# A change to a kernel

A Trainium2 kernel in raw Bass. Each change is traced through the code before it is run; then its result is given, and at the end why.

## The inputs

The reference program's inputs, by name, type and shape:

~~~text
L0_attn_x: float32 [8, 512, 128]
L0_attn_Wq: float32 [128, 128]
L0_attn_bq: float32 [128]
L0_attn_Wk: float32 [128, 128]
L0_attn_bk: float32 [128]
L0_attn_Wv: float32 [128, 128]
L0_attn_bv: float32 [128]
L0_attn_Wo: float32 [128, 128]
L0_attn_bo: float32 [128]
L0_ffn_W1: float32 [8, 128, 512]
L0_ffn_b1: float32 [8, 512]
L0_ffn_W2: float32 [8, 512, 128]
L0_ffn_b2: float32 [8, 128]
L0_ffn_Wr: float32 [128, 8]
L0_ffn_br: float32 [8]
L1_attn_Wq: float32 [128, 128]
L1_attn_Wk: float32 [128, 128]
L1_attn_Wv: float32 [128, 128]
L1_attn_Wo: float32 [128, 128]
L1_ffn_router_w: float32 [16, 128]
L1_ffn_router_b: float32 [16]
L1_ffn_w1: float32 [16, 128, 512]
L1_ffn_b1: float32 [16, 512]
L1_ffn_w2: float32 [16, 512, 128]
L1_ffn_b2: float32 [16, 128]
~~~

## The kernel

This version passes the check below. Parts that the changes do not touch are left out, as marked.

~~~python
from contextlib import ExitStack
import concourse.bass as bass
import numpy as np
from concourse import mybir
ALU = mybir.AluOpType
ACT = mybir.ActivationFunctionType
F32 = mybir.dt.float32
BF16 = mybir.dt.bfloat16
I32 = mybir.dt.int32
U32 = mybir.dt.uint32
AX_X = mybir.AxisListType.X
P = 128
D = 128
BATCHES, SEQ = 8, 512
TOKENS = BATCHES * SEQ
NT = TOKENS // P
GT = SEQ // P
NG = NT // GT
HEADS = 16
HD = D // HEADS
DFF = 512
FC = DFF // P
LN_EPS = 1e-5
ROOT_GUESS = float(0x5f3759df)
CAPACITY = -(-5 * TOKENS * 2 // (4 * 16))
E0, S0 = 8, 1
E1, S1 = 16, CAPACITY // P
MAIN, SHORT = 3, S1 - 3
MOE = [dict(E=E0, S=S0, tiles=TOKENS * 2 // (S0 * P) + E0 - 1), dict(E=E1, S=MAIN, tiles=2 * E1)]
assert CAPACITY == S1 * P and NG * E1 == P
PAIRS = 2 * TOKENS
REGION = 2 * TOKENS
PADDING = float(2 ** 20)
SPARE = MOE[0]["tiles"] * S0 * P - PAIRS
# ... lines 35 to 42 stand in the diff
PRODUCTS = PARTS * PARTS
QK_ROWS = PRODUCTS * HD
STACK = 96
M_ROW = QK_ROWS
HALF = 64
GROUPS = NG * 4
# ... lines 49 to 55 left out
LATE = 16
XCHUNKS = NG
# ... lines 58 to 63 stand in the diff
FRONTS = 4
ROOTS = NG - 2
KNOWN = 4
SOON = 25
LEAD = 4
# ... lines 69 to 78 stand in the diff
                    ("region", E1), ("spare", BLOCKS), ("segrow", NG * E0 + 1), ("segplace0", NG * E0), ("segplace1", NG * E0),
                    ("tile", 1), ("tilerow", 1), ("blockmask", D), ("headmask", HEADS),
                    ("rope_c", SEQ), ("rope_s", SEQ)]:
        out[name] = (at, n)
        at += n
    return out, at
# ... lines 85 to 117 left out
def weight_layout():
    at, out = 0, {}
# ... lines 120 to 123 left out
def build(nc, x_in, cst_in, w_in, ex0_in, ex1_in, out):
# ... lines 125 to 127 left out
    with ctx:
        def sb(name, shape, dt=F32):
            return ctx.enter_context(nc.sbuf_tensor(name, shape, dt))
        def sem(name):
            return ctx.enter_context(nc.semaphore(name))
# ... lines 133 to 136 left out
        LN = sb("LN", [P, 12, NT])
        MEAN, RSTD = LN[:, 0, :], LN[:, 1, :]
# ... lines 139 to 142 left out
        PS = ctx.enter_context(nc.psum_tensor("PS", [P, 8 * 512], F32))
        def bank(n, a=0, b=512):
            return PS[:, 512 * n + a:512 * n + b]
# ... lines 146 to 151 left out
        ident = cst("ident")
        arena = sb("arena", [P, ARENA])
# ... lines 154 to 170 left out
        cv = Carver()
# ... lines 172 to 184 left out
        SEG = cv([E0 + NG * E0 + 1])
# ... lines 186 to 188 left out
        TS = cv([1], I32)
        CNT = cv([E0], I32)
        ET0 = cv([1], I32)
        TS0 = cv([1], I32)
        FULL = cv([E0])
        TAKEN = cv([E0])
        XRB = cv([2, 2, GT, ROW])
        RKB = cv([2, GT * E0])
        shared = cv.at
        XR = cv([2, NT, ROW])
        assert cv.at == RING_AT
        WE = cv([RING, WROW])
# ... lines 201 to 206 stand in the diff
        LOWER = cv([E1, E1])
        behind = cv.at
        assert behind == BEHIND_AT
        cv = Carver()
        cv.at = shared
        QS = cv([QK_RING, 4, SEQ], BF16)
# ... lines 213 to 224 stand in the diff
        AT = cv([SEQ])
        assert cv.at == SPLIT_AT
        QF = cv([2, SEQ])
        QT = cv([2, SEQ])
        QR = cv([2, SEQ])
        QP = cv([PARTS, 2, SEQ], BF16)
        cv = Carver()
        cv.at = behind
# ... lines 233 to 244 left out
        FILL = sb("FILL", [P, S1, ROW])
        ones_bf = sb("ones_bf", [P, P], BF16)
        before_bf = sb("before_bf", [P, P], BF16)
        BUFS = [nc.dram_tensor("dispatched0", (E0 * REGION + SPARE, ROW), F32).ap(),
                nc.dram_tensor("dispatched1", (E1 * REGION, ROW), F32).ap(),
                nc.dram_tensor("dispatched2", (E1 * REGION, ROW), F32).ap()]
        YK = nc.dram_tensor("expert_out", (PAIRS + BLOCKS * P, D), F32).ap()
        QKD = nc.dram_tensor("qk_products", (BATCHES, 2, PRODUCTS, P, SEQ), BF16).ap()
        s_rows = [sem(f"rows_in{c}") for c in range(max(XCHUNKS, XRING))]
# ... lines 254 to 266 left out
        s_counts, s_tiles, s_tails = sem("counts_done"), sem("tiles_ready"), sem("tails_cleared")
        s_sum1, s_counts1, s_late = sem("last_choices_summed"), sem("late_counts_done"), sem("late_tiles_ready")
# ... lines 269 to 275 stand in the diff
        s_y, s_yc = sem("y_done"), sem("y_copied")
        s_yo = [sem(f"y_scattered{r}") for r in range(BLOCKS // S0 // PAIR)]
# ... lines 278 to 297 left out
        s_m, s_mr = sem("max_scores_done"), sem("max_done")
# ... lines 299 to 315 left out
        def ffn_of(L):
            return sum(k in (FFN0, FFN1) for k in SUBLAYERS[:L])
        FFNS = [k for k in SUBLAYERS if k in (FFN0, FFN1)]
        def moe_of(f):
            return MOE[0 if FFNS[f] == FFN0 else 1]
        def first_kind(f):
# ... lines 322 to 344 stand in the diff
            return sum(16 * size(f, tau) for tau in range(n) if sign_of(f, tau) == r)
        def shared_by(f):
            return PAIR if moe_of(f)["E"] == E0 else 1
        def sign_of(f, tau):
            return tau % out_ring(f) // shared_by(f)
        def out_ring(f):
            return BLOCKS // moe_of(f)["S"]
        def size(f, tau):
            return SHORT if moe_of(f)["E"] == E1 and tau >= E1 else moe_of(f)["S"]
# ... lines 354 to 365 left out
        def hidden_chunk(S, q):
            return bank(q, 0, S * P)
        def under_attention(L):
            return L > 0 and SUBLAYERS[L - 1] == ATTN
# ... lines 370 to 380 left out
            return min(MOE[0]["tiles"], ((b + 1) * GT * P * 2 + E0 * (S0 * P - 1)) // (S0 * P))
# ... lines 382 to 385 left out
        def begin(L):
            return early_tiles(L) if under_attention(L) else 0
        def outputs_of(L, b):
            return max(tiles_to(b), early_tiles(L) + E0 - 1 if early_tiles(L) else 0)
        def start_of(L, b):
            if b >= NG - 2:
                return MOE[0]["tiles"] + 1 + 4 * (b - NG + 2)
            if carries(L):
                return max(tiles_to(b) + 8 + b, early_tiles(L) + E0 + 6 + 4 * b)
            return max(tiles_to(b) + 12, early_tiles(L) + E0 + 10 + 4 * b)
# ... lines 396 to 399 left out
        def early_starting(L, c):
            return [b for b in range(combined_within(L)) if start_of(L, b) == c]
# ... lines 402 to 414 left out
            whole = min(moe_of(f)["tiles"], -(-n // shared_by(f)) * shared_by(f))
# ... lines 416 to 432 left out
        def _(sp):
            xs, n = x_in.rearrange("(t p) d -> p t d", p=P), NT // XCHUNKS
            for c in range(XCHUNKS):
                sp.dma_start(X[:, n * c:n * c + n, :], xs[:, n * c:n * c + n, :]).then_inc(s_rows[c], 16)
# ... lines 437 to 442 left out
            def clear_experts(buf, e, s_done):
                sp.dma_start(buf[e * REGION:e * REGION + CAPACITY, :].rearrange("(p r) c -> p r c", p=P),
# ... lines 445 to 451 stand in the diff
            sp.wait_ge(s_fill0, 1)
            for a in range(SPARE_AT, SPARE_AT + SPARE, S0 * P):
                sp.dma_start(BUFS[0][a:a + S0 * P, :].rearrange("(p r) c -> p r c", p=P),
                             FILL[:, 0:S0, :]).then_inc(s_cleared, 16)
# ... lines 456 to 458 left out
            def store_keys(b, n):
                sp.dma_start(QKD[b, 1, PARTS * n:PARTS * n + PARTS].rearrange("a r t -> r a t"),
                             QP[:, n, 1, :].unsqueeze(1).to_broadcast((P, PARTS, SEQ))).then_inc(s_qd, 16)
# ... lines 462 to 468 left out
            def load_stacks(G):
                b, g, r, z = G // 4, G % 4, G % QK_RING, G % HI_RING
                q, k = [QKD[b, w].rearrange("a (d h) t -> (a d) (h t)", h=HEADS) for w in range(2)]
                own = slice(4 * g * SEQ, 4 * (g + 1) * SEQ)
                upper = slice((4 * g + 2) * SEQ, 4 * (g + 1) * SEQ)
                if G >= HI_RING:
                    sp.wait_ge(s_m, 8 * (G - HI_RING) + 8)
                if G >= QK_RING:
                    sp.wait_ge(s_e, 16 * (G - QK_RING) + 16)
                sp.dma_start(QS[0:QK_ROWS, r].rearrange("r h t -> r (h t)"), q[:, own]).then_inc(s_st[r], 16)
                sp.dma_start(KS[0:QK_ROWS, r].rearrange("r h t -> r (h t)"), k[:, own]).then_inc(s_st[r], 16)
                sp.dma_start(QH[HALF:P, z].rearrange("r h t -> r (h t)"), q[0:HALF, upper]).then_inc(s_hi_in[z], 16)
                sp.dma_start(KH[HALF:P, z].rearrange("r h t -> r (h t)"), k[0:HALF, upper]).then_inc(s_hi_in[z], 16)
# ... lines 482 to 511 stand in the diff
                    for u in range(2):
                        sp.wait_ge(s_batch[u], 16 * 2 * GT * ((KNOWN + 1 - u) // 2))
# ... lines 514 to 528 stand in the diff
                        sp.wait_ge(s_batch[u], 16 * 2 * GT * (NG // 2))
                else:
# ... lines 531 to 542 stand in the diff
                    first_stacks()
# ... lines 544 to 552 left out
            def sixteen(L):
                f = ffn_of(L)
                T0, tiles = TILES0[f], MOE[1]["tiles"]
# ... lines 556 to 568 left out
                def rows_in(tau):
                    if tau < tiles:
                        r, S_ = tau % XRING, size(f, tau)
                        sp.dma_start(XP[:, r, 0:S_, :], buf[bass.ds(row_of(tau), S_ * P), :]
                                     .rearrange("(j p) c -> p j c", p=P)).then_inc(s_rows[r], 16)
                def expert_in(tau):
                    sp.dma_start(WE[:, tau % RING, :], ex1_in[bass.ds(expert_of(tau), 1)].rearrange("o p n -> p (o n)"))\
                      .then_inc(s_we[tau % RING], 16)
# ... lines 577 to 581 left out
                for tau in range(RING, tiles):
                    sp.wait_ge(s_yc, T0 + tau - (RING - 1))
# ... lines 584 to 588 left out
            def attention(L):
                def max_rows(G):
                    r = G % QK_RING
                    sp.wait_ge(s_nmt, G + 1)
                    rows = QS[M_ROW:M_ROW + 2, r].rearrange("o h (a t) -> o (h a) t", t=P)
                    for n in range(BLOCKS32):
                        sp.dma_start(rows[:, :, 32 * n:32 * n + 32], NMT[32 * n:32 * n + 32, :]).then_inc(s_nmi[r], 16)
# ... lines 596 to 600 left out
                for G in range(-1, GROUPS):
                    b, g = G // 4, G % 4
                    if HI_RING <= G + 3 < GROUPS:
# ... lines 604 to 606 left out
                    if 0 <= G + 1 < GROUPS:
                        max_rows(G + 1)
                    if 0 <= G < E1:
                        clear_experts(BUFS[2], G, s_cleared2)
                    if g == 0 and batch(b + 1):
# ... lines 612 to 619 stand in the diff
                elif kind == FFN1:
                    sixteen(L)
                elif kind == ATTN:
# ... lines 623 to 625 left out
        def _(pool):
            nc.gpsimd.memset(FILL[:, :, 0:D], 0.0).then_inc(s_zero, 1)
            chain = Chain(pool, s_pool_chain)
            pool.wait_ge(s_zero, 1)
            pool.memset(FILL[:, :, D:D + 1], PADDING).then_inc(s_fill0, 1)
# ... lines 631 to 636 left out
            def moe(L):
                f = ffn_of(L)
                m, T0 = moe_of(f), TILES0[ffn_of(L)]
                S, tiles = m["S"], m["tiles"]
# ... lines 641 to 647 left out
                def scatter(tau):
                    r, at = sign_of(f, tau), tau % out_ring(f) * S
                    pool.wait_ge(s_id, T0 + tau + 1)
                    pool.wait_ge(s_yc, T0 + tau + 1)
                    pool.nop(nofuse=True)
                    for s in range(at, at + size(f, tau)):
                        pool.indirect_dma_start(YK, bass.IndirectOffsetOnAxis(ap=ID[:, s:s + 1], axis=0),
                                                YS[:, s, :], None).then_inc(s_yo[r], 16)
# ... lines 656 to 750 left out
            def route_rows(L, r):
                u, t0 = r % 2, r * GT
                cols = slice(t0, t0 + GT)
                rows = XRB[:, u]
# ... lines 755 to 762 left out
                pool.tensor_copy(rows[:, 1, :, 0:D], rows[:, 0, :, 0:D]).then_inc(s_row, 1)
            def route_send(L, r, step=None):
# ... lines 765 to 774 left out
                if r == KNOWN - 1:
                    more.then_inc(s_known, 1)
                    pool.wait_ge(s_known, first_kind(f) + 1)
# ... lines 778 to 789 left out
            def send_rows(L, r, step=None):
                u, t0, n = r % 2, r * GT, NG * ffn_of(L) + r + 1
                rows = XRB[:, u]
                pool.wait_ge(s_slot, n)
                pool.wait_ge(s_row, n)
                for j in range(GT):
                    for k in range(2):
                        if step is not None:
                            pool.wait_ge(s_mr, min(2 * (step + 2 * j + k) + 8 * AHEAD, 8 * GROUPS))
                        pool.indirect_dma_start(BUFS[0], bass.IndirectOffsetOnAxis(ap=SLOT[:, k, t0 + j:t0 + j + 1], axis=0),
                                                rows[:, k, j, :], None).then_inc(s_batch[u], 16)
# ... lines 801 to 808 left out
        def _(act):
# ... lines 810 to 821 left out
            def front_single(b):
# ... lines 823 to 825 left out
                for j in range(GT):
                    t = b * GT + j
                    ins = act.activation(XS[:, b % 2, j, :], X[:, t, :], ACT.Identity,
                                         bias=LN[:, 8, t:t + 1], scale=RSTD[:, t:t + 1])
                ins.then_inc(s_l1x, 1)
            def scale_rows(b, z):
                act.wait_ge(s_fn, z + b + 1)
                for j in range(GT):
                    t = b * GT + j
                    ins = act.activation(XR[:, 0, t, 0:D], X[:, t, :], ACT.Identity,
                                         bias=LN[:, 8, t:t + 1], scale=RSTD[:, t:t + 1])
# ... lines 837 to 841 left out
            def route(L):
# ... lines 843 to 847 left out
                for b in range(NG):
                    scale_rows(b, 0)
# ... lines 850 to 863 stand in the diff
            def clear_tails(f):
                act.wait_ge(s_fill0, 1)
                act.wait_ge(s_tiles, first_kind(f) + 1)
                for e in range(E0 // 2, E0):
                    end = act.value_load(CNT[0:1, e:e + 1], min_val=e * REGION, max_val=e * REGION + TOKENS)
                    act.dma_start(BUFS[0][bass.ds(end, S0 * P), :].rearrange("(p r) c -> p r c", p=P),
                                  FILL[:, 0:S0, :]).then_inc(s_tails, 16)
            def moe(L):
                f = ffn_of(L)
                m = moe_of(f)
# ... lines 874 to 883 stand in the diff
                    act.wait_ge(s_ft, NG + b + 1)
                    act.activation(XT[:, b % 2, :], bank(7), ACT.Copy).then_inc(s_fc, 1)
                def first_rows():
                    act.wait_ge(s_d0, 1)
                    for j in range(GT):
                        ins = act.activation(XS[:, 0, j, :], X[:, j, :], ACT.Identity,
                                             bias=LN[:, 8, j:j + 1], scale=RSTD[:, j:j + 1])
# ... lines 891 to 935 left out
            def attention(L):
# ... lines 937 to 949 left out
                def ranks(r, n=7):
                    act.wait_ge(s_rank, NG * ffn_of(L + 1) + r + 1)
# ... lines 952 to 956 left out
                def last_rows():
                    rows = XRB[:, (NG - 1) % 2]
                    act.wait_ge(s_xs2, NG)
                    act.activation(rows[:, 1, :, 0:D], rows[:, 0, :, 0:D], ACT.Copy).then_inc(s_row, 1)
# ... lines 961 to 1002 left out
                for G in range(4 - EARLY, GROUPS + 1):
                    for j in range(4):
                        step(G, j)
                f, r = ffn_of(L + 1), NG - 1
                ranks(NG - 2, 2)
                out_rows(r)
                last_deviation()
# ... lines 1010 to 1015 stand in the diff
                for tau in range(4, BEGUN):
                    tile_gelus(f, tau)
            def linear(L):
                f = ffn_of(L + 1)
                def centre(rows, b, s, s_mid, n):
                    act.wait_ge(s, n)
                    for j in range(GT):
                        t = b * GT + j
                        ins = act.activation(rows[:, j, 0:D], X[:, t, :], ACT.Identity, bias=LN[:, 8, t:t + 1])
                    ins.then_inc(s_mid, 1)
                def scale(rows, b, s_mid, s_in, s_out, n):
# ... lines 1027 to 1131 left out
        def _(pe):
# ... lines 1133 to 1144 left out
            def count_first(L, out):
                pe.wait_ge(s_known, first_kind(ffn_of(L)) + 1)
# ... lines 1147 to 1183 left out
            def count_all(f, out):
                pe.wait_ge(s_sum, first_kind(f) + 1)
                pe.matmul(out.rearrange("p (a b) -> p a b", b=E0), ones_bf[:, :],
                          SUM[:, 1:NG + 1, 0:E0], start=True, stop=True).then_inc(s_counts, 1)
            def tile_turn(f, tau):
                T0, r, S = TILES0[f], tau % XRING, size(f, tau)
                pe.wait_ge(s_rows[r], 16 * row_loads(f, tau))
                if tau > 0:
                    pe.wait_ge(s_xpc, T0 + tau)
                for s in range(S):
                    mm = pe.transpose(bank(4, P * s, P * s + P), XP[:, r, s, 0:D], ident)
# ... lines 1195 to 1215 stand in the diff
                pe.wait_ge(s_g, tau * FC + (T0 * FC + FC))
                if tau > 0:
# ... lines 1218 to 1224 stand in the diff
                f = ffn_of(L)
                m = moe_of(f)
                E, S, tiles = m["E"], m["S"], m["tiles"]
                if L == 0:
                    route(L)
                if S == S0:
                    if not under_attention(L):
                        count_all(f, bank(6, 0, NG * E))
                    pe.wait_ge(s_tiles, first_kind(f) + 1)
# ... lines 1234 to 1238 left out
                def turn(tau):
                    tile_turn(f, tau)
# ... lines 1241 to 1291 left out
                def find(tau):
                    if E == E0 and tau < tiles:
                        find_expert(f, tau, early_tiles(L))
# ... lines 1295 to 1307 stand in the diff
                    if c < tiles:
# ... lines 1309 to 1333 left out
            def attention(L):
# ... lines 1335 to 1356 left out
                def maxima(G, j, w):
# ... lines 1358 to 1363 left out
                    pe.matmul(bank(2 * w + 1), QH[HALF:P, z, head, P * a:P * a + P], KH[HALF:P, z, head, :],
                              start=True, stop=True).then_inc(s_m, 1)
# ... lines 1366 to 1397 left out
                fr = ffn_of(L + 1)
# ... lines 1399 to 1411 left out
                def step(G, j, read):
# ... lines 1413 to 1419 left out
                    if j == 0 and G == GROUPS:
                        pe.wait_ge(s_mr, 8 * GROUPS)
# ... lines 1422 to 1426 left out
                    if j == 1 and G == GROUPS - 1:
                        pe.wait_ge(s_mr, 8 * GROUPS)
# ... lines 1429 to 1487 left out
                turn_values(GROUPS // 2 - 1)
                pe.wait_ge(s_td, GROUPS // 2)
# ... lines 1490 to 1492 left out
                pe.wait_ge(s_soon, first_kind(fr) + 1)
                find_expert(fr, 0, BEGUN)
                tile_turn(fr, 0)
                pe.wait_ge(s_od, NG)
                turn_rows(r)
                tile_turn(fr, 1)
# ... lines 1499 to 1512 stand in the diff
            def linear(L):
                f = ffn_of(L + 1)
                def turn_front(b):
# ... lines 1516 to 1520 left out
                    for j in range(GT):
                        mm = pe.transpose(bank(0, P * j, P * j + P), XS[:, b % 2, j, :], ident)
# ... lines 1523 to 1617 left out
        def _(dve):
# ... lines 1619 to 1697 left out
            def ids():
                for k in range(2):
                    dve.tensor_scalar(XR[:, k, :, D], cst("tokid"), float(k * TOKENS), None, ALU.add).then_inc(s_dve, 1)
# ... lines 1701 to 1711 left out
            def rope(b, n):
# ... lines 1713 to 1718 left out
                to, bias, turn = ((QF, "bq", rc), (QT, "bqr", rs), (QF, "bk", rc), (QT, "bkr", rs))[n]
# ... lines 1720 to 1733 left out
            def ceilings(counts, n):
                for part in (SEG[:, E0 + n:E0 + n + 1], SW[:, 1, n:n + 1]):
                    dve.memset(part, 0.0).then_inc(s_dve, 1)
# ... lines 1737 to 1747 left out
            def rows_and_experts(f, n, experts, rows, done):
# ... lines 1749 to 1760 left out
                dve.tensor_tensor(rows, SC[:, 2:3], cst("tilerow"), ALU.add).then_inc(done, 1)
            def first_table(f, counts, early):
                n = KNOWN * E0
                each = SEG[:, E0:E0 + n].rearrange("p (b e) -> p b e", e=E0)
                dve.wait_ge(s_soon_counts, first_kind(f) + 1)
# ... lines 1766 to 1779 left out
            def main_counts(f, counts, begun):
                n = NG * E0
                each = SEG[:, E0:E0 + n].rearrange("p (b e) -> p b e", e=E0)
                dve.wait_ge(s_counts, first_kind(f) + 1)
# ... lines 1784 to 1789 left out
                dve.tensor_tensor(CNT[:, :], counts[:, n - E0:n], cst("region")[:, 0:E0], ALU.add).then_inc(s_dve, 1)
# ... lines 1791 to 1798 left out
            def route(L):
                E = E0
                def stats_of(b):
                    dve.wait_ge(s_rows[b], 16)
# ... lines 1803 to 1810 left out
                dve.tensor_copy(before_bf[:, :], cst("before"))
# ... lines 1812 to 1821 left out
                for b in range(NG):
# ... lines 1823 to 1843 left out
                    if b == KNOWN:
                        first_table(0, bank(7, 0, KNOWN * E), SOON)
                dve.wait_ge(s_rope_in, 16)
                dve.wait_ge(s_wt, 16)
# ... lines 1848 to 1858 stand in the diff
                    dve.wait_ge(s_yo[r], scattered(f, r, tau) + scattered0(f, r))
                dve.tensor_tensor(ID[:, own], XP[:, tau % XRING, 0:S, D], cst("spare")[:, own],
# ... lines 1861 to 1867 stand in the diff
            def shares(f):
# ... lines 1869 to 1873 left out
            def even_gates(f):
                gates = shares(f)
                for k in range(2):
                    chain(dve.tensor_scalar(GATE[:, k, :], gates[k], 0.5, None, ALU.mult))
            def moe(L):
                f = ffn_of(L)
                m = moe_of(f)
                E, tiles = m["E"], m["tiles"]
# ... lines 1882 to 1884 left out
                if E == E0 and not under_attention(L):
                    main_counts(f, bank(6, 0, NG * E), early_tiles(L) > 0)
                    main_sums()
# ... lines 1888 to 1896 stand in the diff
                                                       in1=r[9 + k], op0=ALU.mult, op1=ALU.add))
# ... lines 1898 to 1905 left out
                def tile_in(tau):
                    rows_turned(f, tau)
# ... lines 1908 to 1937 left out
                def fill_stack(n):
                    stack, r = (QS, KS)[n % 2], n // 2
                    if n == 0:
# ... lines 1941 to 1952 stand in the diff
                        if front_of(b) == c - 1 and L + 1 < len(SUBLAYERS):
                            moments(b)
                    if prepares(L):
                        for b in early_starting(L, c):
# ... lines 1957 to 1965 left out
                    if c <= tiles:
                        tile_out(c - 1)
# ... lines 1968 to 1973 stand in the diff
                        if c == FIRST + 2:
# ... lines 1975 to 2018 left out
            def attention(L):
# ... lines 2020 to 2025 left out
                def maxima(G, j, w):
                    n = 2 * j + w
                    head, a = n // GT, n % GT
                    dve.wait_ge(s_m, 8 * G + n + 1)
# ... lines 2030 to 2079 left out
                def choose(r, part, bk=7):
                    n = NG * ffn_of(L + 1) + r + 1
                    if part == 0:
                        scores_in(r, E0, bank(bk, 0, GT * E0), n)
                    if part == 1:
                        if r > 0:
                            dve.wait_ge(s_slot, n - 1)
                        chosen_out(r, E0, n)
# ... lines 2088 to 2120 left out
                dve.wait_ge(s_yc, TILES0[ffn_of(L)])
# ... lines 2122 to 2125 left out
                for G in range(4 - EARLY, GROUPS + 1):
# ... lines 2127 to 2129 left out
                normalised(GROUPS // 2 - 1)
                residual(NG - 1)
# ... lines 2132 to 2155 stand in the diff
                f, E = ffn_of(L + 1), E1
                chain(dve.memset(LV[:, :, :, D:D + 1], 1.0))
# ... lines 2158 to 2208 left out
                def choose(r):
                    n = NG * f + r + 1
                    scores_in(r, E, bank(4, 0, GT * E), n)
                    chosen_out(r, E, n)
                    if r == NG - 1:
                        add_chosen(r, E, n).then_inc(s_sum1, 1)
                    else:
                        chain(add_chosen(r, E, n))
# ... lines 2217 to 2260 left out
def kernel(**inputs):
# ... lines 2262 to 2265 left out
    turned = (np.arange(D) // HD) * HD + (np.arange(D) + HD // 2) % HD
# ... lines 2267 to 2305 left out
~~~

## The check

Each version is built for the chip and then run in the instruction-level simulator with its race detector on. The run must end, and the outputs must be finite and agree with the reference within bounds. A version can fail by a data race, a semaphore race, a deadlock, NaN or inf, wrong values, a read of memory that it has not written, or a refusal by the build. The simulator fills memory that was never written with NaN and refuses most reads of bytes that still belong to an earlier tile. The race detector takes semaphore waits and drains, with what follows from them, as order. Queue order serves between TensorE's matmuls and transposes, except in the row-tile case below; on another engine it does not order a compute instruction's write after an earlier compute instruction's read, whatever the distance. It also counts as data races, when nothing orders them, two engines on one PSUM bank and 32-partition quadrant, reads included; two matmuls from different row tiles of one tiling mode into one bank and quadrant; and two Pool instructions in which different Q7 cores both read or both write the same 16 partitions, the cores being counted from each operand's start partition. A wait on an engine's compute instruction covers its earlier compute instructions. Most reads of SBUF or PSUM bytes last written under another tensor's name are refused, padding included.

## Change 1, to the kernel above

~~~diff
--- before.py
+++ after.py
@@ -35,8 +35,9 @@
 SPARE_AT = E0 * REGION - SPARE
 assert SPARE_AT >= (E0 - 1) * REGION + TOKENS + S0 * P
 ROW = D + 1
-UP, DOWN, NARROW = FC * P, FC * D, FC + D
-WROW = UP + DOWN + NARROW
+UP, DOWN = FC * P, FC * D
+STAY = DOWN + FC + D
+WROW = UP + STAY
 FFN0, ATTN, FFN1, LINATTN = range(4)
 SUBLAYERS = [FFN0, ATTN, FFN0, FFN1, LINATTN, FFN1]
 PARTS = 3
@@ -58,6 +59,8 @@
 LRANK = 192
 ROUTER = E0 + GT * E0
 RING = 4
+UPS = 6
+DEEP = 4
 XRING = 8
 PAIR = 2
 BLOCKS = 20
@@ -69,10 +72,11 @@
 BEGUN = 12
 assert SOON <= -(-(KNOWN * GT * P * 2 - E0 * (S0 * P - 1)) // (S0 * P))
 ARENA = 39740
-SPLIT_AT, RING_AT, BEHIND_AT = 35062, 12310, 26754
-PLACES = [[RING_AT + RING * UP + DOWN * n for n in range(5)] + [BEHIND_AT + DOWN * n for n in range(3)],
-          [SPLIT_AT + DOWN * n for n in range(E0)]]
-assert RING * (WROW - UP) >= 5 * DOWN
+RING_AT, BEHIND_AT, UPPER_AT, TURNED_AT, SPLIT_AT = 12310, 26754, 28630, 33494, 35062
+PLACES = [[RING_AT + UPS * UP, RING_AT + UPS * UP + STAY, BEHIND_AT, BEHIND_AT + STAY,
+           UPPER_AT + 512, UPPER_AT + 2048, TURNED_AT, TURNED_AT + STAY],
+          [SPLIT_AT + STAY * n for n in range(E0 - 1)] + [UPPER_AT]]
+assert RING * WROW >= UPS * UP + 2 * STAY
 def constant_layout():
     at, out = 0, {}
     for name, n in [("ident", P), ("before", P), ("ones", P), ("tokid", NT), ("eoff", E1),
@@ -201,6 +205,9 @@
         XP = cv([XRING, MAIN, ROW])
         XPT = cv([PAIR, MAIN * P])
         HT = cv([PAIR, FC, MAIN * P])
+        XPT0 = XPT.rearrange("p a b -> p (a b)")[:, 0:DEEP * P].rearrange("p (a b) -> p a b", a=DEEP)
+        HT0 = HT.rearrange("p a b c -> p (a b c)")[:, 0:DEEP * FC * P]\
+                .rearrange("p (a b c) -> p a b c", a=DEEP, b=FC)
         YS = cv([BLOCKS, D])
         ID = cv([BLOCKS], U32)
         KEY = cv([3, E1])
@@ -213,12 +220,14 @@
         KS = cv([QK_RING, 4, SEQ], BF16)
         PT = cv([2, 4, GT, SEQ])
         assert cv.at >= behind
+        assert cv.at == UPPER_AT
         QH = cv([HI_RING, 2, SEQ], BF16)
         KH = cv([HI_RING, 2, SEQ], BF16)
         VA = cv([V_RING * GT, 2, 4, VPAIR])
         MX = cv([2, 4, GT])
         NMB = cv([2, 4 * GT], BF16)
         NMT = cv([8 * GT], BF16)
+        assert cv.at == TURNED_AT
         OT = cv([SEQ])
         RD = cv([GT, 4, 2])
         AO = cv([GT, D])
@@ -269,7 +278,7 @@
         s_known, s_soon_counts, s_soon = sem("first_choices_summed"), sem("first_counts_done"), sem("first_tiles_ready")
         s_first = sem("first_rows_dispatched")
         s_slot, s_disp = sem("slots_ready"), sem("rows_dispatched")
-        s_we = [sem(f"expert_in{r}") for r in range(RING)]
+        s_we = [sem(f"expert_in{r}") for r in range(UPS)]
         s_stay = sem("experts_in")
         s_xpt, s_xpc = sem("tile_transposed"), sem("tile_copied")
         s_h, s_g = sem("hidden_done"), sem("gelu_done")
@@ -322,23 +331,31 @@
             return sum(k == FFN0 for k in FFNS[:f])
         TILES0 = [sum(moe_of(j)["tiles"] for j in range(f)) for f in range(len(FFNS) + 1)]
         def expert_loads(f, tau):
-            return sum(len(range(tau % RING, moe_of(j)["tiles"], RING)) for j in range(f)) + tau // RING + 1
-        def row_loads(f, tau):
-            def each(j):
-                return 2 if moe_of(j)["E"] == E0 else 1
-            before = sum(each(j) * len(range(tau % XRING, moe_of(j)["tiles"], XRING)) for j in range(f))
-            return (tau % XRING < XCHUNKS) + before + each(f) * (tau // XRING + 1)
+            r = tau % ring_of(f)
+            before = sum(len(range(r, moe_of(j)["tiles"], ring_of(j))) for j in range(f) if r < ring_of(j))
+            return before + tau // ring_of(f) + 1
+        def ring_of(f):
+            return UPS if moe_of(f)["E"] == E0 else RING
+        def lead_of(f):
+            return DEEP - 2 if moe_of(f)["E"] == E0 else 1
+        def halves(f):
+            return DEEP if moe_of(f)["E"] == E0 else PAIR
+        def turned(f, tau, n):
+            return XPT0[:, tau % DEEP, 0:n] if moe_of(f)["E"] == E0 else XPT[:, tau % PAIR, 0:n]
+        def bent(f, tau):
+            return HT0[:, tau % DEEP] if moe_of(f)["E"] == E0 else HT[:, tau % PAIR]
         def stay_of(tau, soon):
             t, n = (ET0, tau) if tau < soon else (ET, tau - soon)
             return t[n:n + 1, 0:1]
-        def biases(f, tau):
-            if moe_of(f)["E"] == E1:
-                return WE[:, tau % RING, UP + DOWN:WROW]
-            return XP[:, tau % XRING, 1:3, :].rearrange("p a b -> p (a b)")[:, 0:NARROW]
         def ups(f, tau):
             if moe_of(f)["E"] == E1:
                 return WE[:, tau % RING, 0:UP]
-            return arena[:, RING_AT + UP * (tau % RING):RING_AT + UP * (tau % RING + 1)]
+            return arena[:, RING_AT + UP * (tau % UPS):RING_AT + UP * (tau % UPS + 1)]
+        def early_of(f):
+            return BEGUN if first_kind(f) else SOON
+        def row_loads(f, tau):
+            before = sum(len(range(tau % XRING, moe_of(j)["tiles"], XRING)) for j in range(f))
+            return (tau % XRING < XCHUNKS) + before + tau // XRING + 1
         def scattered0(f, r):
             return sum(scattered(j, r, moe_of(j)["tiles"]) for j in range(f))
         def scattered(f, r, n):
@@ -445,7 +462,7 @@
                              FILL[:, :, :]).then_inc(s_done, 16)
             def expert_stays(f, e):
                 at = PLACES[first_kind(f)][e]
-                sp.dma_start(arena[:, at:at + DOWN], ex0_in[e, :, UP:UP + DOWN]).then_inc(s_stay, 16)
+                sp.dma_start(arena[:, at:at + STAY], ex0_in[e, :, UP:WROW]).then_inc(s_stay, 16)
             for e in range(E0):
                 expert_stays(0, e)
             sp.wait_ge(s_zero, 1)
@@ -482,30 +499,21 @@
             def eight(L):
                 f = ffn_of(L)
                 k, T0, tiles, soon = first_kind(f), TILES0[f], MOE[0]["tiles"], early_tiles(L)
-                found = {}
                 def rows_in(tau):
-                    if tau < tiles:
-                        r = tau % XRING
-                        t, n = (TS0, tau) if tau < soon else (TS, tau - soon)
-                        row = sp.value_load(t[n:n + 1, 0:1], min_val=0, max_val=E0 * REGION - S0 * P)
-                        found[tau] = row // REGION
-                        sp.dma_start(XP[:, r, 0, :], BUFS[0][bass.ds(row, P), :]).then_inc(s_rows[r], 16)
-                        sp.dma_start(biases(f, tau), ex0_in[bass.ds(found[tau], 1), :, UP + DOWN:WROW]
-                                     .rearrange("o p n -> p (o n)")).then_inc(s_rows[r], 16)
-                def ups_in(tau):
-                    sp.dma_start(ups(f, tau), ex0_in[bass.ds(found[tau], 1), :, 0:UP].rearrange("o p n -> p (o n)"))                      .then_inc(s_we[tau % RING], 16)
-                def follow(tau, rows=True):
-                    sp.wait_ge(s_h, (T0 + tau - (RING - 1)) * FC)
-                    ups_in(tau)
-                    if rows:
-                        sp.wait_ge(s_yc, T0 + tau - RING)
-                        rows_in(tau + XRING - RING - 1)
-                def clear_tails():
-                    sp.wait_ge(s_tiles, k + 1)
-                    for e in range(E0 // 2):
-                        end = sp.value_load(CNT[0:1, e:e + 1], min_val=e * REGION, max_val=e * REGION + TOKENS)
-                        sp.dma_start(BUFS[0][bass.ds(end, S0 * P), :].rearrange("(p r) c -> p r c", p=P),
-                                     FILL[:, 0:S0, :]).then_inc(s_tails, 16)
+                    r = tau % XRING
+                    t, n = (TS0, tau) if tau < soon else (TS, tau - soon)
+                    row = sp.value_load(t[n:n + 1, 0:1], min_val=0, max_val=E0 * REGION - S0 * P)
+                    if tau >= XRING:
+                        sp.wait_ge(s_yc, T0 + tau - (XRING - 1))
+                    sp.dma_start(XP[:, r, 0, :], BUFS[0][bass.ds(row, P), :]).then_inc(s_rows[r], 16)
+                    if tau >= UPS:
+                        sp.wait_ge(s_h, (T0 + tau - (UPS - 1)) * FC)
+                    sp.dma_start(ups(f, tau), ex0_in[bass.ds(row // REGION, 1), :, 0:UP].rearrange("o p n -> p (o n)"))\
+                      .then_inc(s_we[tau % UPS], 16)
+                def clear_tail(e):
+                    end = sp.value_load(CNT[0:1, e:e + 1], min_val=e * REGION, max_val=e * REGION + TOKENS)
+                    sp.dma_start(BUFS[0][bass.ds(end, S0 * P), :].rearrange("(p r) c -> p r c", p=P),
+                                 FILL[:, 0:S0, :]).then_inc(s_tails, 16)
                 if under_attention(L):
                     sp.wait_ge(s_av, GROUPS - 1)
                     sp.wait_ge(s_soon, k + 1)
@@ -514,15 +522,12 @@
                 else:
                     sp.wait_ge(s_soon, k + 1)
                     sp.wait_ge(s_first, 16 * 2 * GT * KNOWN)
-                lead = XRING - RING - 1
-                for tau in range(RING):
+                for tau in range(soon):
                     rows_in(tau)
-                    ups_in(tau)
-                for tau in range(RING, RING + lead):
-                    rows_in(tau)
-                clear_tails()
-                for tau in range(RING, soon - lead):
-                    follow(tau)
+                    if tau == XRING:
+                        sp.wait_ge(s_tiles, k + 1)
+                    if 0 <= tau - XRING < E0 // 2:
+                        clear_tail(tau - XRING)
                 sp.wait_ge(s_tails, 16 * E0 * (k + 1))
                 if under_attention(L):
                     for u in range(2):
@@ -531,12 +536,12 @@
                     sp.wait_ge(s_disp, sent_for(L))
                 if f == 0:
                     sp.wait_ge(s_cleared, CLEARED - 16 * E1)
-                for tau in range(soon - lead, tiles):
-                    follow(tau)
+                for tau in range(soon, tiles):
+                    rows_in(tau)
                     if f == 0 and 0 <= tau - soon < E1:
                         clear_experts(BUFS[1], tau - soon, s_cleared)
                     for b in range(combined_within(L)):
-                        if start_of(L, b) == tau:
+                        if start_of(L, b) + 2 == tau:
                             wait_outputs(sp, f, outputs_of(L, b))
                             load_outputs(sp, L, b)
                 if prepares(L):
@@ -612,8 +617,11 @@
                         store(b + 1)
                     if 0 <= G - (GROUPS - 6) < 4:
                         sp.wait_ge(s_qd, STORES * NG)
-                        for e in range(2 * (G - (GROUPS - 6)), 2 * (G - (GROUPS - 6)) + 2):
+                        for e in range(2 * (G - (GROUPS - 6)), min(E0 - 1, 2 * (G - (GROUPS - 6)) + 2)):
                             expert_stays(ffn_of(L + 1), e)
+                    if G == GROUPS - 2:
+                        sp.wait_ge(s_m, 8 * GROUPS)
+                        expert_stays(ffn_of(L + 1), E0 - 1)
             for L, kind in enumerate(SUBLAYERS):
                 if kind == FFN0:
                     eight(L)
@@ -850,14 +858,20 @@
                     turned_rows(b)
                     second_rows(b, 0)
             def tile_gelus(f, tau):
-                T0, S = TILES0[f], size(f, tau)
+                T0, r, N = TILES0[f], tau % RING, size(f, tau) * P
                 func = ACT.Gelu_apprx_tanh if FFNS[f] == FFN0 else ACT.Gelu
+                if moe_of(f)["E"] == E0:
+                    stay = act.value_load(stay_of(tau, early_of(f)), min_val=0, max_val=ARENA - STAY)
                 for q in range(FC):
+                    if moe_of(f)["E"] == E0:
+                        bias = arena[:, bass.ds(stay + (DOWN + q), 1)]
+                    else:
+                        bias = WE[:, r, 2 * DFF + q:2 * DFF + q + 1]
                     act.wait_ge(s_h, tau * FC + (T0 * FC + q + 1))
-                    if q == 0 and tau >= PAIR:
-                        act.wait_ge(s_y, T0 + tau - (PAIR - 1))
-                    act.activation(HT[:, tau % PAIR, q, 0:S * P], hidden_chunk(S, q),
-                                   func, bias=biases(f, tau)[:, q:q + 1]).then_inc(s_g, 1)
+                    if q == 0 and tau >= halves(f):
+                        act.wait_ge(s_y, T0 + tau - (halves(f) - 1))
+                    act.activation(bent(f, tau)[:, q, 0:N], bank(q, 0, N),
+                                   func, bias=bias).then_inc(s_g, 1)
             def gap_exp(f):
                 act.wait_ge(s_gap, f + 1)
                 act.activation(R1[:, 5, :], R1[:, 4, :], ACT.Exp).then_inc(s_ex, 1)
@@ -874,10 +888,11 @@
                 S, tiles = m["S"], m["tiles"]
                 if L == 0:
                     route(L)
+                if not under_attention(L):
+                    gap_exp(f)
                 if S == S0 and not under_attention(L):
                     clear_tails(f)
-                if not under_attention(L):
-                    gap_exp(f)
+                    act.wait_ge(s_soon, first_kind(f) + 1)
                 def gelus(tau):
                     tile_gelus(f, tau)
                 def carried_rows(b):
@@ -1010,6 +1025,7 @@
                 batch_rows(r)
                 last_rows()
                 gap_exp(f)
+                act.wait_ge(s_soon, first_kind(f) + 1)
                 for tau in range(4):
                     tile_gelus(f, tau)
                 clear_tails(f)
@@ -1195,21 +1211,21 @@
                 mm.then_inc(s_xpt, 1)
             stays = {}
             def find_expert(f, tau, soon):
-                stays[f, tau] = pe.value_load(stay_of(tau, soon), min_val=0, max_val=ARENA - DOWN)
+                stays[f, tau] = pe.value_load(stay_of(tau, soon), min_val=0, max_val=ARENA - STAY)
             def downs(f, tau, q):
                 if moe_of(f)["E"] == E0:
                     return arena[:, bass.ds(stays[f, tau] + q * D, D)]
                 return WE[:, tau % RING, UP + q * D:UP + q * D + D]
             def tile_hidden(f, tau):
-                T0, r, N = TILES0[f], tau % RING, size(f, tau) * P
-                pe.wait_ge(s_we[r], 16 * expert_loads(f, tau))
+                T0, N = TILES0[f], size(f, tau) * P
+                pe.wait_ge(s_we[tau % ring_of(f)], 16 * expert_loads(f, tau))
                 if moe_of(f)["E"] == E0 and tau == 0:
                     pe.wait_ge(s_stay, 16 * E0 * (first_kind(f) + 1))
                 pe.wait_ge(s_xpc, T0 + tau + 1)
                 for q in range(FC):
                     if tau > 0:
-                        pe.wait_ge(s_g, tau * FC + (T0 * FC + q + 1 - FC))
-                    pe.matmul(hidden_chunk(size(f, tau), q), ups(f, tau)[:, q * P:q * P + P], XPT[:, tau % PAIR, 0:N],
+                        pe.wait_ge(s_g, (T0 + tau - 1) * FC + q + 1)
+                    pe.matmul(bank(q, 0, N), ups(f, tau)[:, q * P:q * P + P], turned(f, tau, N),
                               start=True, stop=True).then_inc(s_h, 1)
             def tile_outputs(f, tau):
                 T0 = TILES0[f]
@@ -1218,7 +1234,7 @@
                     pe.wait_ge(s_yc, T0 + tau)
                 for s in range(size(f, tau)):
                     for q in range(FC):
-                        mm = pe.matmul(bank(6, P * s, P * s + P), HT[:, tau % PAIR, q, P * s:P * s + P],
+                        mm = pe.matmul(bank(6, P * s, P * s + P), bent(f, tau)[:, q, P * s:P * s + P],
                                        downs(f, tau, q), start=(q == 0), stop=(q == FC - 1))
                 mm.then_inc(s_y, 1)
             def moe(L):
@@ -1295,13 +1311,14 @@
                 if L == 0:
                     pe.wait_ge(s_soon, first_kind(f) + 1)
                 find(begin(L))
-                turn(begin(L))
-                turn(begin(L) + 1)
+                lead = lead_of(f)
+                for tau in range(begin(L), begin(L) + lead + 1):
+                    turn(tau)
                 hidden(begin(L))
                 find(begin(L) + 1)
                 for c in range(begin(L) + 1, last_step(L) + 1 if carries(L) else tiles + 1):
-                    if c + 1 < tiles:
-                        turn(c + 1)
+                    if c + lead < tiles:
+                        turn(c + lead)
                     if carries(L):
                         for b in starting(L, c - 8):
                             carried_logits(b)
@@ -1499,14 +1516,15 @@
                 route_logits(r)
                 pe.wait_ge(s_xt2, NG - 1)
                 pe.wait_ge(s_rk, NG - 1)
+                tile_turn(fr, 2)
                 tile_hidden(fr, 0)
                 pe.wait_ge(s_lgc, NG * fr + NG)
                 route_ranks(r)
                 count_all(fr, bank(5, 0, NG * E0))
                 for tau in range(1, BEGUN):
                     find_expert(fr, tau, BEGUN)
-                    if tau + 1 < BEGUN:
-                        tile_turn(fr, tau + 1)
+                    if tau + lead_of(fr) < BEGUN:
+                        tile_turn(fr, tau + lead_of(fr))
                     tile_hidden(fr, tau)
                     tile_outputs(fr, tau - 1)
                 tile_outputs(fr, BEGUN - 1)
@@ -1848,11 +1866,16 @@
             def rows_turned(f, tau):
                 T0, n = TILES0[f], size(f, tau) * P
                 dve.wait_ge(s_xpt, T0 + tau + 1)
-                if tau >= PAIR:
-                    dve.wait_ge(s_h, (tau - (PAIR - 1)) * FC + T0 * FC)
-                dve.tensor_copy(XPT[:, tau % PAIR, 0:n], bank(4, 0, n)).then_inc(s_xpc, 1)
+                if tau >= halves(f):
+                    dve.wait_ge(s_h, (tau - (halves(f) - 1)) * FC + T0 * FC)
+                dve.tensor_copy(turned(f, tau, n), bank(4, 0, n)).then_inc(s_xpc, 1)
             def outputs_out(f, tau):
                 T0, n, S = TILES0[f], tau % out_ring(f), size(f, tau)
+                if moe_of(f)["E"] == E0:
+                    stay = dve.value_load(stay_of(tau, early_of(f)), min_val=0, max_val=ARENA - STAY)
+                    bias = arena[:, bass.ds(stay + (DOWN + FC), D)]
+                else:
+                    bias = WE[:, tau % RING, WROW - D:WROW]
                 own = slice(n * moe_of(f)["S"], n * moe_of(f)["S"] + S)
                 if tau >= out_ring(f) and tau % shared_by(f) == 0:
                     r = sign_of(f, tau)
@@ -1861,7 +1884,7 @@
                                   ALU.min).then_inc(s_id, 1)
                 dve.wait_ge(s_y, T0 + tau + 1)
                 dve.tensor_tensor(YS[:, own, :], bank(6, 0, S * P).rearrange("p (a b) -> p a b", a=S),
-                                  biases(f, tau)[:, FC:NARROW].unsqueeze(1).to_broadcast((P, S, D)), ALU.add)\
+                                  bias.unsqueeze(1).to_broadcast((P, S, D)), ALU.add)\
                    .then_inc(s_yc, 1)
             def score_gap(f):
                 dve.tensor_tensor(R1[:, 4, :], BEST[:, 1, :], BEST[:, 0, :], ALU.subtract).then_inc(s_gap, 1)
@@ -1888,9 +1911,7 @@
                     main_rows(f)
                 if not under_attention(L):
                     score_gap(f)
-                if E == E0 and not under_attention(L):
-                    even_gates(f)
-                elif E == E1:
+                if E == E1:
                     gates = shares(f)
                     for k in range(2):
                         chain(dve.scalar_tensor_tensor(out=r[14], in0=PICK[:, k, :], scalar=-float(REGION),
@@ -1941,12 +1962,20 @@
                         dve.wait_ge(s_first, 16 * 2 * GT * KNOWN)
                         dve.wait_ge(s_disp, sent_for(L))
                     dve.memset(stack[HALF:STACK, r], float(n % 2)).then_inc(s_fill, 1)
+                if E == E0 and not under_attention(L):
+                    dve.wait_ge(s_soon, first_kind(f) + 1)
+                    dve.wait_ge(s_tiles, first_kind(f) + 1)
+                elif E == E0:
+                    dve.wait_ge(s_tiles, first_kind(f) + 1)
                 fronts = range(FRONTS if E == E1 else 0)
-                tile_in(begin(L))
-                tile_in(begin(L) + 1)
+                lead = lead_of(f)
+                for tau in range(begin(L), begin(L) + lead + 1):
+                    tile_in(tau)
                 for c in range(begin(L) + 1, last_step(L) + 1 if carries(L) else tiles + 1):
-                    if c + 1 < tiles:
-                        tile_in(c + 1)
+                    if c + lead < tiles:
+                        tile_in(c + lead)
+                    if L == 0 and c == 2 * DEEP:
+                        even_gates(f)
                     for b in fronts:
                         if front_of(b) == c:
                             gather(f, b, 0)
@@ -1968,6 +1997,7 @@
                     if prepares(L):
                         for b in early_starting(L, c):
                             gather(f, b, 1)
+                        for b in early_starting(L, c - 1):
                             group_stats(b * GT).then_inc(s_st1, 1)
                         if 0 <= c - (FIRST - 2 * QK_RING) < 2 * QK_RING:
                             fill_stack(c - (FIRST - 2 * QK_RING))
@@ -2132,24 +2162,26 @@
                 last_rows()
                 rows_turned(f, 0)
                 rows_turned(f, 1)
-                for part in range(2):
-                    choose(NG - 1, part)
+                choose(NG - 1, 0)
+                rows_turned(f, 2)
+                choose(NG - 1, 1)
                 score_gap(f)
                 add_chosen(NG - 1, E0, n).then_inc(s_sum, 1)
                 place(NG - 1, E0, bank(7, 0, GT * E0), n)
+                dve.wait_ge(s_soon, first_kind(f) + 1)
                 main_counts(f, bank(5, 0, NG * E0), True)
-                rows_turned(f, 2)
+                rows_turned(f, 3)
                 outputs_out(f, 0)
                 main_sums()
-                rows_turned(f, 3)
+                rows_turned(f, 4)
                 outputs_out(f, 1)
                 main_rows(f)
-                rows_turned(f, 4)
+                rows_turned(f, 5)
                 outputs_out(f, 2)
                 even_gates(f)
-                for tau in range(4, BEGUN):
-                    if tau + 1 < BEGUN:
-                        rows_turned(f, tau + 1)
+                for tau in range(DEEP, BEGUN):
+                    if tau + lead_of(f) < BEGUN:
+                        rows_turned(f, tau + lead_of(f))
                     outputs_out(f, tau - 1)
                 outputs_out(f, BEGUN - 1)
             def linear(L):
~~~

### Trace

1. Hunks in order.
 - Constants: NARROW is replaced by STAY = 512+132 = 644; WROW stays 1156. UPS=6, DEEP=4. New PLACES.
 - Carver: XPT0 and HT0 are four-deep views; two offset asserts.
 - Semaphores: s_we grows to 6.
 - Helpers: expert_loads, row_loads, ring_of, lead_of, halves, turned, bent, early_of.
 - SP: expert_stays moves 644 words; eight() is rewritten; output loads move to start+2; the last expert is loaded at G = GROUPS-2.
 - ACT: gelu bias comes from a place found by value_load; gap_exp goes before clear_tails; s_soon waits are added.
 - PE: turns run two tiles ahead in FFN0.
 - DVE: the same lead; output bias by value_load; even_gates moves to c == 8; group_stats moves one step later; the attention tail is reordered.

2. Space. The ring starts at 12310 and WE is 4624 words, so it ends at 16934. Six up slots end at 15382, and two stays there end at 16670. Places at 26754 and 27398 end at 28042. Places at 29142 and 30678 end at 29786 and 31322. Places at 33494 and 34138 end at 34782, below SPLIT_AT 35062. PLACES[1]: 35062+7*644 = 39570, below ARENA 39740; the eighth is 28630..29274. The value_load maximum 39096 covers the largest place, 38926. XPT0 uses 512 of 768 words and HT0 2048 of 3072.

3. Do the attention-time stays overwrite live data? The first seven cover QF, QT, QR and part of QP (38134 on); `sp.wait_ge(s_qd, STORES * NG)` covers those stores. The eighth is over QH z=0 and part of z=1. `sp.wait_ge(s_m, 8 * GROUPS)` asks for 256, that is every maxima matmul, and those consumed the QH loads. SP reaches it at G=30 after max_rows(31), whose s_nmt already needs group 31's maxima. No cycle, no race.

4. Up slots written under attention: SP waits `s_av, GROUPS - 1`, so groups 0..30 are done. PT ends at 28630 and has two slots of 8192: slot 0 is 12246..20438. Group 31 sits in slot 1. Six ups end at 15382 and XP ends at 20030, both in slot 0. XPT0 slot 3 (20414..20542) and HT0 reach slot 1, but DVE writes XPT after `residual(NG - 1)`, and the gelus follow s_h of those tiles. Ordered.

5. Places of L=0. From the carver sizes, QH and KH take ring slots of 512 words each. 4864-64 words for QH, KH and VA fit HI_RING=3. Then 29142 covers QH z=1 and some of z=2, and 30678 covers KH z=1 and some of z=2; z=0 of both stays free. SP issues first_stacks() after rows_in(70), which asks for s_yc >= 63. Tiles 64..70 may still read experts 4 and 5. Whether SP waits before loading z=1 and z=2 is in left-out lines, so this place is not closed. The choice that spares exactly z=0 of each is consistent with a wait there, but no printed line shows it.

6. OT, RD, AO and AT under places 6 and 7: they are attention outputs. DVE's `dve.wait_ge(s_yc, TILES0[ffn_of(L)])` stands in attention, asking for all 71 tiles; the writers on other engines are left out.

7. SP loop, first trips: rows_in(0..5) has no waits. tau=6: s_h >= 4. tau=8: s_yc >= 1, s_h >= 12, then s_tiles, then clear_tail(0). Tails 1..3 follow at 9..11, so soon=12 is enough for all four. At L=2 s_tiles comes from main_rows, which needs outputs_out(1) and rows up to 4: all were issued before. Middle, tau=40: s_yc >= 33, s_h >= 140; DVE has tile_out(36) behind it when it needs tile 40 turned. Last, tau=70: s_yc >= 63. No cycle. XP reuse: s_yc of tile tau-8 follows its transpose and its ID read.

8. PE/DVE lead in the tail of attention. PE: turn 0, turn 1, logits, turn 2 (s_xpc >= T0+2), hidden 0, ranks, count_all. DVE: turned 0, 1, choose part 0, turned 2, choose part 1, main_counts. Choose part 0 needs logits issued before turn 2; hidden 0 needs only s_xpc T0+1. Then PE turn 3, hidden 1, outputs 0; DVE turned 3, outputs_out 0. rows_turned(5) asks s_h T0*4+8, given by hidden(1). At tau=4 DVE turns 6 (s_h +12, hidden(2)) and puts out 3. The last are turned 11 at tau=9 and out 11. ACT does gelus 0..3 before clear_tails, whose s_tiles needs only tiles 0 and 1. Closed.

9. Main loop, L=2: begin 12, turns 12, 13, 14. At c=13, turn 15 waits xpc 15, and rows_turned(15) waits s_h for 12 tiles. At c=70 no further turn; c=71 outputs tile 70. HT0 reuse: gelu(tau) waits s_y tau-3, so tile tau-4 has been read.

10. FFN0 to FFN1: gelu 0 writes HT words that belonged to HT0 slots 0..2 with no s_y wait. It waits s_h of the new tile 0, issued on PE after outputs(70); a wait on an engine's compute instruction covers its earlier compute instructions. The same holds for XPT through s_xpt.

11. s_we counts: for FFN1 slot 1, each FFN0 adds range(1,71,6), 12 loads; the slots in `rows_in` match. Slots 4 and 5 are skipped for FFN1 by `if r < ring_of(j)`. row_loads now counts one DMA per tile, as issued.

12. Table reads. DVE waits s_soon and s_tiles, ACT waits s_soon and, in clear_tails, s_tiles. Tiles 4..11 under attention use ET0. Bias bytes: PE's s_stay wait at tile 0 precedes s_h, which ACT waits for, and s_y, which DVE waits for. A register-held [P,1] bias on ACT is new; the Trainium skill states that a bias may be a [128,1] pointer and does not say that a register address is refused. DVE's dynamic read has a shape like PE's downs.

13. L=0: gap_exp before clear_tails needs s_gap, which DVE gives right after main_rows. even_gates at c=8 comes well before the first start, 43.

14. Output loads at start+2: L=0 starts 43, 47, 51, 55, 59, 67, so the last is at 69. With carries, b=5 starts at 68 and loads at 70, inside range(…,71). DVE at c=start already needs row c+2, issued just before; outputs waited for are well behind. No load is lost.

15. group_stats at c+1 follows tile_out(c), which needs gelu(c). If ACT waited on s_st1 before gelu(c), a hang would follow; ACT's loop is left out. For b=5 it is done at c=68. Not closed by a printed line.

16. Weighing: every printed wait and count closes. Two remainders are the first stacks over places 4 and 5 (a race) and whether ACT waits on s_st1 before gelu(c) (a hang), both in unseen lines. The riskiest new access seen is expert 7's stay over QH, closed by `sp.wait_ge(s_m, 8 * GROUPS)`. The forecast is a pass, with a data race as the main alternative.

Verdict before the run: it passes the check (chance of passing: 66 in 100).

### Result

The version passed the check. It also gave the right result on a Trainium2 chip.

## Why change 1 passed

A near version failed with a data race:

~~~text
PsumBankConflict: PSUM bank conflict (core 0): DVE READ(PS) and the earlier PE WRITE(PS) both use PSUM bank 4, partitions 0-31, and nothing orders them: the earlier instruction is PE instruction #110 and engine DVE is only synchronized with PE instructions through #107.
Prior Instruction I-16910 :  PE Matmult wait:S[rows_in3]>=32 out=[dt.float32@PS_set+2432:[[4096, 128], [1, 128]]] in=[dt.float32@CST_set:[[1831, 128], [1, 128]], dt.float32@arena_set+18095:[[39740, 128], [1, 128]]] start_tensor_calc=True stop_tensor_calc=True is_transpose=True tile_size=(128, 128) tile_position=(0, 0)  update:S[tile_transposed]++1
[cut]
~~~

From that version to this one (the hunks that bear on the fault; 6 others are left out):

~~~diff
--- before.py
+++ after.py
@@ -337,10 +337,8 @@
         def ring_of(f):
             return UPS if moe_of(f)["E"] == E0 else RING
-        def back(f):
-            return DEEP if moe_of(f)["E"] == E0 else 1
+        def lead_of(f):
+            return DEEP - 2 if moe_of(f)["E"] == E0 else 1
         def halves(f):
             return DEEP if moe_of(f)["E"] == E0 else PAIR
-        def slot(f, tau):
-            return P * (tau % DEEP) if moe_of(f)["E"] == E0 else 0
         def turned(f, tau, n):
             return XPT0[:, tau % DEEP, 0:n] if moe_of(f)["E"] == E0 else XPT[:, tau % PAIR, 0:n]
@@ -1207,9 +1205,8 @@
                 T0, r, S = TILES0[f], tau % XRING, size(f, tau)
                 pe.wait_ge(s_rows[r], 16 * row_loads(f, tau))
-                if tau >= back(f):
-                    pe.wait_ge(s_xpc, T0 + tau - (back(f) - 1))
-                at = slot(f, tau)
+                if tau > 0:
+                    pe.wait_ge(s_xpc, T0 + tau)
                 for s in range(S):
-                    mm = pe.transpose(bank(4, at + P * s, at + P * s + P), XP[:, r, s, 0:D], ident)
+                    mm = pe.transpose(bank(4, P * s, P * s + P), XP[:, r, s, 0:D], ident)
                 mm.then_inc(s_xpt, 1)
             stays = {}
@@ -1227,17 +1224,16 @@
                 pe.wait_ge(s_xpc, T0 + tau + 1)
                 for q in range(FC):
-                    if tau >= back(f):
-                        pe.wait_ge(s_g, (T0 + tau - back(f)) * FC + q + 1)
-                    pe.matmul(bank(q, slot(f, tau), slot(f, tau) + N), ups(f, tau)[:, q * P:q * P + P], turned(f, tau, N),
+                    if tau > 0:
+                        pe.wait_ge(s_g, (T0 + tau - 1) * FC + q + 1)
+                    pe.matmul(bank(q, 0, N), ups(f, tau)[:, q * P:q * P + P], turned(f, tau, N),
                               start=True, stop=True).then_inc(s_h, 1)
             def tile_outputs(f, tau):
                 T0 = TILES0[f]
                 pe.wait_ge(s_g, tau * FC + (T0 * FC + FC))
-                if tau >= back(f):
-                    pe.wait_ge(s_yc, T0 + tau - (back(f) - 1))
-                at = slot(f, tau)
+                if tau > 0:
+                    pe.wait_ge(s_yc, T0 + tau)
                 for s in range(size(f, tau)):
                     for q in range(FC):
-                        mm = pe.matmul(bank(6, at + P * s, at + P * s + P), bent(f, tau)[:, q, P * s:P * s + P],
+                        mm = pe.matmul(bank(6, P * s, P * s + P), bent(f, tau)[:, q, P * s:P * s + P],
                                        downs(f, tau, q), start=(q == 0), stop=(q == FC - 1))
                 mm.then_inc(s_y, 1)
@@ -1874,7 +1869,7 @@
                 if tau >= halves(f):
                     dve.wait_ge(s_h, (tau - (halves(f) - 1)) * FC + T0 * FC)
-                dve.tensor_copy(turned(f, tau, n), bank(4, slot(f, tau), slot(f, tau) + n)).then_inc(s_xpc, 1)
+                dve.tensor_copy(turned(f, tau, n), bank(4, 0, n)).then_inc(s_xpc, 1)
             def outputs_out(f, tau):
-                T0, n, S, at = TILES0[f], tau % out_ring(f), size(f, tau), slot(f, tau)
+                T0, n, S = TILES0[f], tau % out_ring(f), size(f, tau)
                 if moe_of(f)["E"] == E0:
                     stay = dve.value_load(stay_of(tau, early_of(f)), min_val=0, max_val=ARENA - STAY)
@@ -1889,5 +1884,5 @@
                                   ALU.min).then_inc(s_id, 1)
                 dve.wait_ge(s_y, T0 + tau + 1)
-                dve.tensor_tensor(YS[:, own, :], bank(6, at, at + S * P).rearrange("p (a b) -> p a b", a=S),
+                dve.tensor_tensor(YS[:, own, :], bank(6, 0, S * P).rearrange("p (a b) -> p a b", a=S),
                                   bias.unsqueeze(1).to_broadcast((P, S, D)), ALU.add)\
                    .then_inc(s_yc, 1)
~~~

The easiest place to break is bank 4. FFN0 tiles are now transposed two ahead, while every tile uses the same words, `bank(4, P * s, P * s + P)`. In `tile_turn`, `pe.wait_ge(s_xpc, T0 + tau)` lets PE write only after DVE has copied all earlier tiles out. DVE's next read waits `s_xpt` at `T0 + tau + 1`. Accesses to the bank therefore alternate.

The near version gave each of four successive tiles its own 128 columns through `slot`, and waited `s_xpc` only for `tau >= back(f)`. Its message shows a transpose at PS+2432. That is bank 4 (2048) plus 384, so `tau % DEEP` is 3; `wait:S[rows_in3]>=32` fits tile 3 of the first FFN0. That write had no `s_xpc` wait, while DVE, synchronized only through PE #107, read the bank. The read is likely the copy of tile 0, as three later transposes would make #110; the message does not name it.

The check's rule and the PSUM page both decide by bank and quadrant, so disjoint columns give no protection. The hidden and output matmuls used the same scheme in banks 0 to 3 and 6. Here `(T0 + tau - 1) * FC + q + 1` on `s_g` and `T0 + tau` on `s_yc` order them. Whether those banks would also have been reported is not run.

The trace in hindsight. The forecast was right. Steps 8 and 9 come nearest: they run the two-tile lead against `s_xpc` and `s_h` and find no cycle. Neither asks whether PE's write and DVE's read can meet in bank 4, so the near version's fault was never tested.

Step 5 is false at "Tiles 64..70 may still read": `s_yc >= 63` covers tiles 0..62, so tile 63 may still read too.

Step 5 (first stacks over places 4 and 5), step 6 (other engines' writers) and step 15 (whether ACT waits on `s_st1`) rested on left-out lines. The pass shows no race or hang there under the checker. Step 12's doubt about a register-addressed bias on ACT is settled for the build, and the correct chip result agrees.

To carry over. When a pipeline between PE and another engine is made deeper, check each PSUM bank for one engine writing while the other reads, and require a wait per bank and quadrant. Separate columns of one bank are not separate buffers.
